# Reordered closing of the software pipeline: the last attention outputs and the last two feed-forward steps, with a new PSUM bank schedule

A Trainium2 kernel in raw Bass, reviewed for correctness before it was run.

## The reference

~~~python
import numpy as np
import jax
import jax.numpy as jnp
def _softmax(x, axis=-1):
    return jax.nn.softmax(x, axis=axis)
def _gelu(x):
    return jax.nn.gelu(x, approximate=True)
def _silu(x):
    return jax.nn.silu(x)
def _sigmoid(x):
    return jax.nn.sigmoid(x)
def _layernorm(x, axis=-1, eps=1e-05):
    m = jnp.mean(x, axis=axis, keepdims=True)
    v = jnp.var(x, axis=axis, keepdims=True)
    return (x - m) / jnp.sqrt(v + eps)
def _scatter_add(tgt, idx, src, axis=0):
    return tgt.at[idx].add(src)
def _segment_sum(src, seg, n):
    return jax.ops.segment_sum(src, seg, n)
kernel_name = 'mk_macaron_d1_jaxref_r8_618fbc'
def setup_inputs(seed: int=0):
    np.random.seed(seed)
    _w = jnp.asarray
    def _L0_attn_setup():
        import jax, jax.numpy as jnp
        import numpy as np
        B, L, D_MODEL = (4, 256, 128)
        N_HEADS, FEAT, HEAD_DIM = (16, 16, 64)
        CHUNK = 128
        EPS = 1e-12
        def taylor_exp(x):
            f = x.shape[-1]
            r2 = jnp.sqrt(jnp.asarray(2.0, x.dtype))
            rd = jnp.sqrt(jnp.asarray(float(f), x.dtype))
            rrd = jnp.sqrt(rd)
            x2 = (x[..., :, None] * x[..., None, :]).reshape(*x.shape[:-1], f * f) / r2
            ones = jnp.ones_like(x[..., :1])
            return jnp.concatenate([ones, x / rrd, x2 / rd], axis=-1)
        key = jax.random.key(seed)
        k1, k2, k3, k4, k5 = jax.random.split(key, 5)
        s = 0.02
        return {'hidden_states': jax.random.normal(k1, (B, L, D_MODEL), jnp.float32), 'Wq': jax.random.normal(k2, (N_HEADS * FEAT, D_MODEL), jnp.float32) * s, 'Wk': jax.random.normal(k3, (N_HEADS * FEAT, D_MODEL), jnp.float32) * s, 'Wv': jax.random.normal(k4, (N_HEADS * HEAD_DIM, D_MODEL), jnp.float32) * s, 'Wo': jax.random.normal(k5, (D_MODEL, N_HEADS * HEAD_DIM), jnp.float32) * s}
    _L0_attn_in = _L0_attn_setup()
    def _L0_ffn_setup():
        import jax, jax.numpy as jnp
        import numpy as np
        B, S, D = (4, 256, 128)
        P = 9
        DM = D // 4
        EPS = 1e-05
        def _mix(x, mix_kernel):
            xp = jnp.pad(x, ((0, 0), (1, 1), (0, 0)))
            return mix_kernel[0] * xp[:, :-2] + mix_kernel[1] * xp[:, 1:-1] + mix_kernel[2] * xp[:, 2:]
        def _layernorm(h, gamma, beta):
            mu = jnp.mean(h, axis=-1, keepdims=True)
            var = jnp.var(h, axis=-1, keepdims=True)
            return (h - mu) * jax.lax.rsqrt(var + EPS) * gamma + beta
        key = jax.random.key(seed)
        ks = jax.random.split(key, 12)
        sc_in = 1.0 / np.sqrt(D)
        sc_mid = 1.0 / np.sqrt(DM)
        return {'x': jax.random.normal(ks[0], (B, S, D), dtype=jnp.float32), 'mix_kernel': jax.random.normal(ks[1], (3, D), dtype=jnp.float32) * 0.5, 'W1': jax.random.normal(ks[2], (P, D, DM), dtype=jnp.float32) * sc_in, 'b1': jnp.zeros((P, DM), dtype=jnp.float32), 'W2': jax.random.normal(ks[3], (P, DM, D), dtype=jnp.float32) * sc_mid, 'b2': jnp.zeros((P, D), dtype=jnp.float32), 'Wo1': jax.random.normal(ks[4], (D, DM), dtype=jnp.float32) * sc_in, 'bo1': jnp.zeros((DM,), dtype=jnp.float32), 'Wo2': jax.random.normal(ks[5], (DM, P), dtype=jnp.float32) * sc_mid, 'bo2': jnp.zeros((P,), dtype=jnp.float32), 'gamma': jnp.ones((D,), dtype=jnp.float32), 'beta': jnp.zeros((D,), dtype=jnp.float32)}
    _L0_ffn_in = _L0_ffn_setup()
    _d = {'L0_attn_hidden_states': _L0_attn_in['hidden_states'], 'L0_attn_Wq': _L0_attn_in['Wq'], 'L0_attn_Wk': _L0_attn_in['Wk'], 'L0_attn_Wv': _L0_attn_in['Wv'], 'L0_attn_Wo': _L0_attn_in['Wo'], 'L0_ffn_mix_kernel': _L0_ffn_in['mix_kernel'], 'L0_ffn_W1': _L0_ffn_in['W1'], 'L0_ffn_b1': _L0_ffn_in['b1'], 'L0_ffn_W2': _L0_ffn_in['W2'], 'L0_ffn_b2': _L0_ffn_in['b2'], 'L0_ffn_Wo1': _L0_ffn_in['Wo1'], 'L0_ffn_bo1': _L0_ffn_in['bo1'], 'L0_ffn_Wo2': _L0_ffn_in['Wo2'], 'L0_ffn_bo2': _L0_ffn_in['bo2'], 'L0_ffn_gamma': _L0_ffn_in['gamma'], 'L0_ffn_beta': _L0_ffn_in['beta']}
    _x0 = _d['L0_attn_hidden_states']
    _d['L0_attn_hidden_states'] = jax.random.normal(jax.random.fold_in(jax.random.key(seed), 1), (8, 256, 128), dtype=_x0.dtype)
    del _x0
    return _d
def reference(L0_attn_hidden_states, L0_attn_Wq, L0_attn_Wk, L0_attn_Wv, L0_attn_Wo, L0_ffn_mix_kernel, L0_ffn_W1, L0_ffn_b1, L0_ffn_W2, L0_ffn_b2, L0_ffn_Wo1, L0_ffn_bo1, L0_ffn_Wo2, L0_ffn_bo2, L0_ffn_gamma, L0_ffn_beta):
    def _L0_attn_ref(hidden_states, Wq, Wk, Wv, Wo):
        import jax, jax.numpy as jnp
        import numpy as np
        B, L, D_MODEL = (4, 256, 128)
        N_HEADS, FEAT, HEAD_DIM = (16, 16, 64)
        CHUNK = 128
        EPS = 1e-12
        def taylor_exp(x):
            f = x.shape[-1]
            r2 = jnp.sqrt(jnp.asarray(2.0, x.dtype))
            rd = jnp.sqrt(jnp.asarray(float(f), x.dtype))
            rrd = jnp.sqrt(rd)
            x2 = (x[..., :, None] * x[..., None, :]).reshape(*x.shape[:-1], f * f) / r2
            ones = jnp.ones_like(x[..., :1])
            return jnp.concatenate([ones, x / rrd, x2 / rd], axis=-1)
        b, l, _ = hidden_states.shape
        q = (hidden_states @ Wq.T).reshape(b, l, N_HEADS, FEAT).transpose(0, 2, 1, 3)
        k = (hidden_states @ Wk.T).reshape(b, l, N_HEADS, FEAT).transpose(0, 2, 1, 3)
        v = (hidden_states @ Wv.T).reshape(b, l, N_HEADS, HEAD_DIM).transpose(0, 2, 1, 3)
        qf = taylor_exp(q)
        kf = taylor_exp(k)
        De = qf.shape[-1]
        n = l // CHUNK
        qc = jnp.moveaxis(qf.reshape(b, N_HEADS, n, CHUNK, De), 2, 0)
        kc = jnp.moveaxis(kf.reshape(b, N_HEADS, n, CHUNK, De), 2, 0)
        vc = jnp.moveaxis(v.reshape(b, N_HEADS, n, CHUNK, HEAD_DIM), 2, 0)
        mask = jnp.tril(jnp.ones((CHUNK, CHUNK), qf.dtype))
        def step(carry, xs):
            S, z = carry
            qi, ki, vi = xs
            attn = jnp.einsum('bhid,bhjd->bhij', qi, ki) * mask
            num = jnp.einsum('bhij,bhje->bhie', attn, vi) + jnp.einsum('bhid,bhde->bhie', qi, S)
            den = attn.sum(-1) + jnp.einsum('bhid,bhd->bhi', qi, z)
            yi = num / (den[..., None] + EPS)
            S = S + jnp.einsum('bhjd,bhje->bhde', ki, vi)
            z = z + ki.sum(2)
            return ((S, z), yi)
        S0 = jnp.zeros((b, N_HEADS, De, HEAD_DIM), qf.dtype)
        z0 = jnp.zeros((b, N_HEADS, De), qf.dtype)
        _, ys = jax.lax.scan(step, (S0, z0), (qc, kc, vc))
        y = jnp.moveaxis(ys, 0, 2).reshape(b, N_HEADS, l, HEAD_DIM)
        y = y.transpose(0, 2, 1, 3).reshape(b, l, N_HEADS * HEAD_DIM)
        return y @ Wo.T
    def _L0_ffn_ref(x, mix_kernel, W1, b1, W2, b2, Wo1, bo1, Wo2, bo2, gamma, beta):
        import jax, jax.numpy as jnp
        import numpy as np
        B, S, D = (4, 256, 128)
        P = 9
        DM = D // 4
        EPS = 1e-05
        def _mix(x, mix_kernel):
            xp = jnp.pad(x, ((0, 0), (1, 1), (0, 0)))
            return mix_kernel[0] * xp[:, :-2] + mix_kernel[1] * xp[:, 1:-1] + mix_kernel[2] * xp[:, 2:]
        def _layernorm(h, gamma, beta):
            mu = jnp.mean(h, axis=-1, keepdims=True)
            var = jnp.var(h, axis=-1, keepdims=True)
            return (h - mu) * jax.lax.rsqrt(var + EPS) * gamma + beta
        x_mixed = _mix(x, mix_kernel)
        h = jnp.einsum('bsd,pdm->bspm', x_mixed, W1) + b1
        stacked_paths = jnp.einsum('bspm,pmd->bspd', h, W2) + b2
        scores = jnp.tanh(x_mixed @ Wo1 + bo1) @ Wo2 + bo2
        idx = jnp.argmax(scores, axis=-1)
        weights = jax.nn.one_hot(idx, P, dtype=stacked_paths.dtype)
        collapsed = jnp.einsum('bspd,bsp->bsd', stacked_paths, weights)
        return _layernorm(x + collapsed, gamma, beta)
    x = L0_attn_hidden_states
    x = x + 0.5 * _L0_ffn_ref(_layernorm(x, axis=-1), L0_ffn_mix_kernel, L0_ffn_W1, L0_ffn_b1, L0_ffn_W2, L0_ffn_b2, L0_ffn_Wo1, L0_ffn_bo1, L0_ffn_Wo2, L0_ffn_bo2, L0_ffn_gamma, L0_ffn_beta)
    x = x + _L0_attn_ref(_layernorm(x, axis=-1), L0_attn_Wq, L0_attn_Wk, L0_attn_Wv, L0_attn_Wo)
    x = x + 0.5 * _L0_ffn_ref(_layernorm(x, axis=-1), L0_ffn_mix_kernel, L0_ffn_W1, L0_ffn_b1, L0_ffn_W2, L0_ffn_b2, L0_ffn_Wo1, L0_ffn_bo1, L0_ffn_Wo2, L0_ffn_bo2, L0_ffn_gamma, L0_ffn_beta)
    return x
_drawn_inputs = setup_inputs
def setup_inputs(seed=0):
    import zlib
    import numpy as np
    out = dict(_drawn_inputs(seed))
    spreads = {'L0_ffn_b1': (0.0, 0.1),
     'L0_ffn_b2': (0.0, 0.1),
     'L0_ffn_bo1': (0.0, 0.1),
     'L0_ffn_bo2': (0.0, 0.1),
     'L0_ffn_gamma': (1.0, 0.2),
     'L0_ffn_beta': (0.0, 0.1)}
    factors = {'L0_attn_Wq': 6.984, 'L0_attn_Wk': 7.061}
    for name, (base, spread) in spreads.items():
        noise = np.random.default_rng([zlib.crc32(name.encode()), seed]).standard_normal(out[name].shape)
        drawn = base * np.exp(spread * noise) if base else spread * noise
        out[name] = jnp.asarray(drawn.astype(out[name].dtype))
    for name, factor in factors.items():
        out[name] = (out[name] * factor).astype(out[name].dtype)
    return out
~~~

## The kernel before

This version passed the check below.

Parts that the change does not touch are left out, as marked.

~~~python
from contextlib import ExitStack
import concourse.bass as bass
from concourse import mybir
F32 = mybir.dt.float32
BF16 = mybir.dt.bfloat16
ALU = mybir.AluOpType
ACT = mybir.ActivationFunctionType
AX = mybir.AxisListType
P = 128
NSEQ, L, D = 8, 256, 128
NT = L // P
HEADS, FEAT, HD = 16, 16, 64
GROUP = 4
NG = HEADS // GROUP
HALF = HD // 2
PATHS, DM = 9, 32
HID = PATHS * DM
LAST = NSEQ + 2
SLAB = 4
KCH = (PATHS + HID) // 3
QSLOT = (0, 0, 0, 1, 1, 2)
KSLOT = (0, 1, 2, 0, 1, 0)
NSLOT = len(QSLOT)
STACK_COUNT = 16 * 2 * NSLOT
EPS_LN = 1e-5
EPS_DEN = 1e-12
FULL = ["fxt", "v1", "th", "v3", "sc", "h0", "h1", "h2", "h3", "ht0", "ht1", "ht2", "ht3", "b0", "b1",
        "w2", "o", "axt", "q", "k", "v0", "v2"]
CLOSING = [(NSEQ + 1, n) for n in ("fxt", "th", "sc", "b0", "b1", "h1", "o", "h0", "ht1", "ht0")] + \
    [(LAST, "fxt"), (NSEQ + 1, "w2")] + [(LAST, n) for n in ("th", "h2", "sc", "h3", "ht2", "ht3", "w2")]
FIRST = ["fxt", "th", "sc", "bias", "h0", "h1", "ht0", "ht1", "w2", "wq", "wk", "wv0", "wv1",
         "axt", "q", "k", "v0", "v2", "wo0", "wo1"]
BANK = {"fxt": 0, "v1": 1, "th": 2, "v3": 0, "sc": 1, "h0": 2, "h1": 0, "h2": 1, "h3": 2,
        "ht0": 0, "ht1": 1, "ht2": 2, "ht3": 0, "b0": 1, "b1": 2, "w2": 0, "o": 1, "axt": 2,
        "q": 0, "k": 1, "v0": 2, "v2": 1,
        "wq": 1, "wk": 2, "wv0": 0, "wv1": 1, "bias": 0, "wo0": 0, "wo1": 2}
CLOSING_BANK = {(NSEQ + 1, "w2"): 1, (LAST, "h2"): 0, (LAST, "ht2"): 1, (LAST, "w2"): 2}
NBANK = 3
FIRST_LOOP = 3
DVE_STEPS = 11
POOL_STEPS = 9
def in_loop(t):
    return not isinstance(t, int)
def ends(t):
    return not isinstance(t, int) or 2 <= t < LAST
def attends(t):
    return not isinstance(t, int) or 1 <= t <= NSEQ
def prepares(t):
    return not isinstance(t, int) or t < NSEQ
def tiles(t):
    if not isinstance(t, int) or FIRST_LOOP <= t < NSEQ:
        return slice(0, SLAB)
    return slice(NT, SLAB) if t in (NSEQ, LAST) else slice(0, NT)
def scaled_on_vector(t):
    return isinstance(t, int) and (t == 0 or t >= LAST)
def tile_range(t):
    return range(tiles(t).start, tiles(t).stop)
def order(t):
    if isinstance(t, int) and t == 0:
        return FIRST
    dropped = [f"{h}{j}" for h in ("h", "ht") for j in range(SLAB) if j not in tile_range(t)]
    if not ends(t):
        dropped += ["b0", "b1", "o"]
    if not attends(t):
        dropped += ["v1", "v3"]
    if not prepares(t):
        dropped += ["axt", "q", "k", "v0", "v2"]
    return [n for n in FULL if n not in dropped]
def on_bank(names, b):
    return sum(BANK[n] == b for n in names)
def fills_before_step(b, t):
    n = 0
    for u in range(FIRST_LOOP if not isinstance(t, int) else t):
        n += on_bank(order(u), b)
    return n if isinstance(t, int) else (t - FIRST_LOOP) * on_bank(FULL, b) + n
def fills_before(name, t):
    if isinstance(t, int) and t > NSEQ:
        banks = [CLOSING_BANK.get(use, BANK[use[1]]) for use in CLOSING]
        i = CLOSING.index((t, name))
        return banks[i], fills_before_step(banks[i], NSEQ + 1) + banks[:i].count(banks[i])
    b = BANK[name]
    return b, fills_before_step(b, t) + on_bank(order(t)[:order(t).index(name)], b)
def fills_through_last_out(t):
    b = BANK["o"]
    after = ["axt", "q", "k", "v0", "v2"] if prepares(t - 1) else []
    return b, fills_before_step(b, t) - on_bank(after, b)
def macaron(nc, x_d, wq_d, wk_d, wv_d, wo_d, mix_d, w1_d, b1_d, w2_d, b2_d, wo1_d, bo1_d, wo2_d, bo2_d,
            gamma_d, beta_d, out_d):
    with ExitStack() as ctx:
        def sb(name, shape, dt=F32):
            return ctx.enter_context(nc.sbuf_tensor(name, shape, dt))
        def ps(name, shape):
            return ctx.enter_context(nc.psum_tensor(name, shape, F32))
        def sem(name):
            return ctx.enter_context(nc.semaphore(name))
        ident = sb("ident", [P, P])
        causal = sb("causal", [P, P])
        head_row = sb("head_row", [P, NG, HALF])
# ... lines 99 to 128 left out
        X = sb("X", [P, SLAB, D])
# ... lines 130 to 160 left out
        V = sb("V", [P, NT, HEADS * HD])
        A = [sb(f"A{i}", [P, 4, GROUP, P]) for i in range(2)]
# ... lines 163 to 169 left out
        S = ps("S", [P, 3, 512])
        N = ps("N", [P, 512])
        Dn = ps("Dn", [P, 512])
        G = [ps(f"G{i}", [P, 512]) for i in range(NBANK)]
# ... lines 174 to 312 left out
        def _(pool):
# ... lines 314 to 367 left out
            def attention_constants():
# ... lines 369 to 382 left out
                for c in range(3):
                    select(v, ALU.not_equal, 1.0, -NG * c, [[-1, NG], [-HALF, GROUP], [0, HALF]], 1,
                           const_ready if c == 2 else None)
            def residual(t):
                j = tiles(t)
                if isinstance(t, int) and t == 0:
# ... lines 389 to 400 left out
            def sum_keys(t, g):
# ... lines 402 to 405 left out
                pool.tensor_tensor(a[:, 3, :, :], a[:, 2, :, :], a[:, 0, :, :], ALU.add).then_inc(sum_ready, 1)
            def keep_residuals(t):
                if ends(t):
                    if not (isinstance(t, int) and t == 2):
                        b, n = fills_through_last_out(t)
                        wait_apart(pool, (emptied[b], n))
                    link.then(pool.tensor_scalar(x_res[:, :, :], x_kept[:, :, :], 1.0, 1.0, ALU.mult, ALU.mult))
                    pool.sem_inc(x_res_ready, 1)
                if attends(t):
                    wait_apart(pool, (x_new_ready, 2 * t - 1))
                    pool.tensor_scalar(x_kept[:, :, :], x_new[:, 0:NT, :], 1.0, 1.0, ALU.mult, ALU.mult)\
                        .then_inc(kept_ready, 1)
            def cut_inverse(seq):
                wait_apart(pool, (rden_ready, seq + 1))
                for i, (src, dst) in enumerate(((rden, rden_rest), (rden_rest, rden_parts))):
# ... lines 421 to 429 left out
            def second_parts(t):
                for i in range(2):
                    b, n = fills_before("qk"[i], t)
                    waits = [(emptied[b], n + 1)]
                    if not (isinstance(t, int) and t == 0):
                        waits.append((stack_loaded, STACK_COUNT * t))
                    wait_apart(pool, *waits)
                    pool.tensor_scalar(parts[:, i, 1, :], rest[:, i, :], 1.0, 1.0, ALU.mult, ALU.mult)\
                        .then_inc(part_ready[1], 1)
            def step(t):
                residual(t)
                if isinstance(t, int) and t == 0:
                    attention_constants()
                keep_residuals(t)
                if ends(t):
                    cut_inverse(t - 2)
                if isinstance(t, int) and t > NSEQ:
                    if t < LAST:
                        input_scaling(t + 1)
                    output_scaling(t)
                    return
                if attends(t):
                    off_diagonal(t, 0)
                    sum_keys(t, 0)
                output_scaling(t)
                if attends(t):
                    off_diagonal(t, 1)
                    sum_keys(t, 1)
                if prepares(t):
                    inverse_std(a_moments, a_rstd, a_moments_ready, a_rstd_ready, t, slice(0, NT))
                if attends(t):
                    off_diagonal(t, 2)
                    sum_keys(t, 2)
                input_scaling(t + 1)
                if attends(t):
                    off_diagonal(t, 3)
                if prepares(t):
                    second_parts(t)
                if attends(t):
                    sum_keys(t, 3)
            input_scaling(0)
            constants()
            step(0)
            for t in range(1, FIRST_LOOP):
                step(t)
            first = link.n
            with pool.Fori(FIRST_LOOP, NSEQ) as t:
                link.base, link.n = (t - FIRST_LOOP) * POOL_STEPS + first, 0
                step(t)
                assert link.n == POOL_STEPS
            link.base, link.n = first + POOL_STEPS * (NSEQ - FIRST_LOOP), 0
            for t in range(NSEQ, LAST + 1):
                step(t)
        @block.scalar
        def _(act):
            def copy(out, src):
                return act.activation(out, src, ACT.Copy)
            def take_weights(*names):
                for name in names:
                    g_, done = await_filled(act, name)
                    src = g_[:, :]
                    if name in ("wq", "wk"):
                        dst, src = {"wq": wqT, "wk": wkT}[name][:, :, :, :], by_feature(g_)
                    elif name in ("wv0", "wv1"):
                        i = int(name[2])
# ... lines 495 to 499 left out
            for signal in (squared[0], squared[1], num_ready, den_ready):
                act.sem_inc(signal, 1)
            def norm_in(t):
                act.wait_ge(in_rstd, t + 1)
                for j in tile_range(t):
# ... lines 505 to 507 left out
            def transposed_slab(t):
                g_, done = await_filled(act, "fxt", t)
                if not (isinstance(t, int) and t == 0):
                    act.wait_ge(xm_ready, t)
                else:
                    act.wait_ge(zeros_ready, 1)
                s = slice(tiles(t).start // NT, tiles(t).stop // NT)
                copy(xT[:, s, 1:L + 1], g_[:, :].rearrange("p (s t) -> p s t", s=NT)[:, s, :]).then_inc(done, 1)
            def tanh(t):
                g_, done = await_filled(act, "th", t)
                if isinstance(t, int) and t == 0:
                    act.wait_ge(gate_loaded, 16 * 3)
                rows = slice(DM * tiles(t).start, DM * tiles(t).stop)
                act.activation(th[rows, :], g_[rows, 0:P], ACT.Tanh, bias=bo1[rows, 0:1]).then_inc(done, 1)
            def hidden_transposed(t, j):
                g_, done = await_filled(act, f"ht{j}", t)
                copy(hT[0:KCH, j, :], g_[0:KCH, 0:3 * P]).then_inc(done, 1)
            def square(t, g):
                n = (t - 1) * NG + g
                a = A[g % 2]
                for p, (dst, src) in enumerate(((a[:, 0, :, :], S[:, 0, :].rearrange("p (h q) -> p h q", h=GROUP)),
# ... lines 529 to 533 left out
                    act.activation(dst, src, ACT.Square, bias=1.0, scale=0.25).then_inc(squared[p], 1)
            def take_num(seq, g):
                act.wait_ge(av_done, seq * NG + g + 1)
                if g % 2 == 0 and ends(seq + 1):
                    b, n = fills_before(f"b{g // 2}", seq + 1)
                    act.wait_ge(emptied[b], n + 1)
                copy(num[:, g, :, :], N[:, :].rearrange("p (e q) -> p e q", e=2)).then_inc(num_ready, 1)
            def take_den(seq):
                act.wait_ge(av_done, (seq + 1) * NG)
                act.activation(den[:, :], Dn[:, 0:L], ACT.Identity, bias=eps[:, 0:1]).then_inc(den_ready, 1)
            def first_parts(t):
# ... lines 545 to 550 left out
                g_, done = await_filled(act, f"v{i}", t)
                copy(V[:, i // 2, 512 * (i % 2):512 * (i % 2) + 512], g_[:, :]).then_inc(done, 1)
            def step(t):
                first = isinstance(t, int) and t == 0
                transposed_slab(t)
                if ends(t):
                    take_den(t - 2)
                if attends(t):
                    take_value(t, 1)
                tanh(t)
                if ends(t):
                    take_num(t - 2, 3)
                if isinstance(t, int) and t == NSEQ + 1:
                    hidden_transposed(t, 1)
                    hidden_transposed(t, 0)
                    return
                if attends(t):
                    take_value(t, 3)
                    square(t, 0)
                for j in tile_range(t):
                    hidden_transposed(t, j)
                if first:
                    take_weights("wq", "wk", "wv0", "wv1")
                if attends(t):
                    square(t, 1)
                    take_num(t - 1, 0)
                    square(t, 2)
                if prepares(t):
                    g_, done = await_filled(act, "axt", t)
                    copy(xaT[:, :], g_[:, 0:L]).then_inc(done, 1)
                if attends(t):
# ... lines 582 to 588 left out
                    take_value(t, 0)
                if attends(t):
                    take_num(t - 1, 2)
                if prepares(t):
                    take_value(t, 2)
                if first:
                    take_weights("wo0", "wo1")
            step(0)
            for t in range(1, FIRST_LOOP):
                step(t)
            with act.Fori(FIRST_LOOP, NSEQ) as t:
                step(t)
            for t in range(NSEQ, LAST + 1):
                step(t)
        @block.vector
        def _(dve):
            link = Chain(dve, dve_step)
            def statistics(src, st, mo, tiles, signal):
                for i in tiles:
                    ins = dve.bn_stats(st[:, i, :], src[:, i, :])
                link.mark(ins)
                wait_apart(dve, (link.sem, link.base + link.n))
                for i in tiles:
                    ins = dve.bn_aggr(mo[:, i, :], st[:, i, :])
                ins.then_inc(signal, 1)
            def normalise(dst, src, mo, rs, tiles):
# ... lines 615 to 617 left out
                return ins
            def norm_in_statistics(t):
                if not (isinstance(t, int) and t > NSEQ):
                    dve.wait_ge(x_loaded, 16 * t + 16)
                if not isinstance(t, int) or t > 2:
                    b, n = fills_before("o", t - 1)
                    dve.wait_ge(emptied[b], n + 1)
                statistics(X, stats, moments, tile_range(t), in_moments)
            def norm_in(t):
                dve.wait_ge(in_rstd, t + 1)
                normalise(xn, X, moments, rstd, tile_range(t)).then_inc(xn_ready, 1)
            def mix_tokens(t):
                b, n = fills_before("fxt", t)
                dve.wait_ge(emptied[b], n + 1)
                if isinstance(t, int) and t == 0:
                    dve.wait_ge(mix_loaded, 16)
# ... lines 634 to 637 left out
                dve.scalar_tensor_tensor(xm[:, s, :], xT[:, s, 2:L + 2], mix[:, 2:3], xm[:, s, :],
                                         ALU.mult, ALU.add).then_inc(xm_ready, 1)
            def choose_path(t):
                g_, done = await_filled(dve, "sc", t)
                j = tiles(t)
                n = j.stop - j.start
                if isinstance(t, int) and t == 0:
                    dve.wait_ge(gate_loaded, 16 * 3)
                dve.tensor_tensor(score[:, j, :], g_[:, 0:n * PATHS].rearrange("p (a b) -> p a b", b=PATHS),
                                  bo2[:, j, :], ALU.add).then_inc(done, 1)
                dve.wait_ge(done, fills_before("sc", t)[1] + 1)
                link.then(dve.tensor_reduce(best[:, j], score[:, j, :], AX.X, ALU.max))
                wide = best[:, j].unsqueeze(2).to_broadcast([P, n, PATHS])
# ... lines 651 to 654 left out
            def bias_rows():
                g_, done = await_filled(dve, "bias")
                dve.tensor_tensor(w2[0:PATHS, 0, :], g_[0:PATHS, 0:D], b2[:, :], ALU.add).then_inc(done, 1)
            def mask_hidden(t, j):
                g_, done = await_filled(dve, f"h{j}", t)
                dve.tensor_tensor(hm[:, j, PATHS:].rearrange("p (a b) -> p a b", b=DM),
# ... lines 661 to 678 left out
            def scale_out(t, half):
# ... lines 680 to 688 left out
                if half == 0 and not (isinstance(t, int) and t == 0):
                    dve.wait_ge(kept_ready, min(t, NSEQ) if isinstance(t, int) else t)
                if half == 1 and isinstance(t, int) and t >= NSEQ:
                    dve.wait_ge(stored, 16 * (NSEQ - 3 if t == NSEQ else NSEQ - 1))
                for i in range(j.start, j.stop):
                    ins = dve.scalar_tensor_tensor(x_new[:, i, :], zn[:, i, :], z_rstd[:, i:i + 1], xb[:, i, :],
# ... lines 695 to 699 left out
            def norm_seq(t):
                dve.wait_ge(a_rstd_ready, t + 1)
                normalise(xa, x_new, a_moments, a_rstd, range(NT)).then_inc(xa_ready, 1)
            def split_rest(t):
                for i, name in enumerate("qk"):
# ... lines 705 to 713 left out
            def mask_diagonal(t, g):
# ... lines 715 to 720 left out
                dve.scalar_tensor_tensor(a, a, 1.0, causal[:, :].unsqueeze(1).to_broadcast([P, 2 * GROUP, P]),
                                         ALU.add, ALU.mult).then_inc(diag_ready, 1)
            def invert_den(seq):
                dve.wait_ge(den_ready, seq + 2)
                dve.reciprocal(rden[:, :], den[:, :]).then_inc(rden_ready, 1)
            def divide(t, i):
                g_, done = await_filled(dve, f"b{i}", t)
                dve.wait_ge(num_ready, (t - 2) * NG + 2 * i + 3)
                wide = g_[:, :].rearrange("p (g q) -> p g q", g=2).unsqueeze(2).to_broadcast([P, 2, 2, L])
                dve.tensor_tensor(yT[:, 2 * i:2 * i + 2, :, :], num[:, 2 * i:2 * i + 2, :, :], wide,
                                  ALU.mult).then_inc(done, 1)
            def add_attention(t):
                g_, done = await_filled(dve, "o", t)
                dve.wait_ge(x_res_ready, t - 1)
                dve.wait_ge(xb_ready, t + 1)
                j = slice(0, NT) if isinstance(t, int) and t == NSEQ else slice(NT, SLAB)
                dve.tensor_tensor(X[:, j, :], g_[:, 0:L].rearrange("p (a b) -> p a b", b=D),
                                  x_res[:, :, :], ALU.add).then_inc(done, 1)
            def step(t):
                mix_tokens(t)
                if isinstance(t, int) and t == NSEQ + 1:
                    ending_step(t)
                    return
                if ends(t):
                    invert_den(t - 2)
                choose_path(t)
                if isinstance(t, int) and t == 0:
                    bias_rows()
                for j in tile_range(t):
                    mask_hidden(t, j)
                if attends(t):
                    mask_diagonal(t, 0)
                if ends(t):
                    divide(t, 0)
                    divide(t, 1)
                add_paths(t)
                centre_out(t)
                if attends(t):
                    mask_diagonal(t, 1)
                scale_out(t, 0)
                if prepares(t):
                    norm_seq_statistics(t)
                scale_out(t, 1)
                if prepares(t):
                    norm_seq(t)
                if attends(t):
                    mask_diagonal(t, 2)
                if ends(t):
                    add_attention(t)
                norm_in_statistics(t + 1)
                if prepares(t):
                    split_rest(t)
                if attends(t):
                    mask_diagonal(t, 3)
                if prepares(t):
                    third_parts(t)
            def ending_step(t):
                invert_den(t - 2)
                choose_path(t)
                divide(t, 0)
                divide(t, 1)
                mask_hidden(t, 1)
                mask_hidden(t, 0)
                add_attention(t)
                norm_in_statistics(t + 1)
                norm_in(t + 1)
                mix_tokens(t + 1)
                add_paths(t)
                centre_out(t)
            def last_step(t):
                choose_path(t)
                mask_hidden(t, 2)
                mask_hidden(t, 3)
                scale_out(t - 1, 0)
                scale_out(t - 1, 1)
                add_paths(t)
                centre_out(t)
                scale_out(t, 0)
                scale_out(t, 1)
            norm_in_statistics(0)
            norm_in(0)
            step(0)
            for t in range(1, FIRST_LOOP):
                step(t)
            first = link.n
            with dve.Fori(FIRST_LOOP, NSEQ) as t:
                link.base, link.n = (t - FIRST_LOOP) * DVE_STEPS + first, 0
                step(t)
                assert link.n == DVE_STEPS, link.n
            link.base, link.n = first + DVE_STEPS * (NSEQ - FIRST_LOOP), 0
            step(NSEQ)
            step(NSEQ + 1)
            last_step(LAST)
        @block.tensor
        def _(pe):
            pe.wait_ge(ident_ready, 1)
            def transpose_weights(*names):
                for name in names:
                    i = 4 * int(name[2]) if len(name) == 3 else 0
                    if name[1] == "o":
                        pe.wait_ge(wo_loaded, 16 * 2)
                        sources = [wo_in[:, c % 2, c // 2, :] for c in range(i, i + 4)]
                    else:
                        pe.wait_ge(qkv_loaded, 16 * 3)
                        sources = {"wq": [wq_in[:, c, :] for c in range(2)],
                                   "wk": [wk_in[:, c, :] for c in range(2)],
                                   "wv": [wv_in[:, c, :] for c in range(i, i + 4)]}[name[0:2]]
                    g_, done = await_bank(pe, name)
                    for c, src in enumerate(sources):
                        mm = pe.transpose(g_[:, P * c:P * (c + 1)], src, ident[:, :])
                    mm.then_inc(done, 1)
            def path_biases():
                pe.wait_ge(diag_weights_ready, 1)
                pe.wait_ge(bias_loaded, 16 * 3)
                g_, done = await_bank(pe, "bias")
                for c in range(3):
                    mm = pe.matmul(g_[0:PATHS, 0:D], b1_diag[:, c, :], w2_paths[:, c, :], start=(c == 0),
                                   stop=(c == 2))
                mm.then_inc(done, 1)
            def transpose_slab(t):
                pe.wait_ge(xn_ready, t + 1)
                g_, done = await_bank(pe, "fxt", t)
                for j in tile_range(t):
                    mm = pe.transpose(g_[:, P * j:P * (j + 1)], xn[:, j, :], ident[:, :])
                mm.then_inc(done, 1)
            xm_tiles = xm[:, :, :].rearrange("p s t -> p (s t)")
            def gate_hidden(t):
                if isinstance(t, int) and t == 0:
                    pe.wait_ge(ffn_loaded, 16 * 2)
                pe.wait_ge(xm_ready, t + 1)
                g_, done = await_bank(pe, "th", t, known=True)
                for j in tile_range(t):
                    mm = pe.matmul(g_[DM * j:DM * (j + 1), 0:P], wo1[:, :], xm_tiles[:, P * j:P * (j + 1)],
                                   start=True, stop=True, skip_group_check=True)
                mm.then_inc(done, 1)
            def gate_scores(t):
                b, n = fills_before("th", t)
                pe.wait_ge(emptied[b], n + 1)
                if isinstance(t, int) and t == 0:
                    pe.wait_ge(diag_weights_ready, 1)
                g_, done = await_bank(pe, "sc", t, known=True)
                j = tiles(t)
                rows = slice(DM * j.start, DM * j.stop)
                pe.matmul(g_[:, 0:PATHS * (j.stop - j.start)], th[rows, :],
                          wo2_diag[rows, j, :].rearrange("p j a -> p (j a)"), start=True, stop=True)\
                    .then_inc(done, 1)
            def path_hidden(t, j):
                g_, done = await_bank(pe, f"h{j}", t, known=(j == 0))
                pe.matmul(g_[:, 0:HID], xm_tiles[:, P * j:P * (j + 1)], w1[:, :, :].rearrange("p a b -> p (a b)"),
                          start=True, stop=True).then_inc(done, 1)
# ... lines 871 to 878 left out
            def path_out(t):
                if isinstance(t, int) and t == 0:
                    b, n = fills_before("bias", 0)
                    pe.wait_ge(emptied[b], n + 1)
                    pe.wait_ge(w2_loaded, 16 * 2)
                g_, done = await_bank(pe, "w2", t)
                for j in tile_range(t):
                    if not in_loop(t):
                        b, n = fills_before(f"ht{j}", t)
                        pe.wait_ge(emptied[b], n + 1)
                    for c in range(3):
                        mm = pe.matmul(g_[:, D * j:D * (j + 1)], hT[0:KCH, j, P * c:P * (c + 1)], w2[0:KCH, c, :],
                                       start=(c == 0), stop=(c == 2))
                mm.then_inc(done, 1)
            def scores(t, g):
                n = (t - 1) * NG + g
# ... lines 895 to 899 left out
                for h, a in enumerate(at):
                    mm = pe.matmul(S[:, 0, P * h:P * (h + 1)], ks[:, a + P:a + L], qs[:, a + P:a + L],
                                   start=True, stop=True)
                mm.then_inc(s_filled[0], 1)
                for h, a in enumerate(at):
                    mm = pe.matmul(S[:, 1 + h // 2, L * (h % 2):L * (h % 2 + 1)], ks[:, a:a + P], qs[:, a:a + L],
                                   start=True, stop=True)
                mm.then_inc(s_filled[1], 1)
            def values(seq, g):
                n = seq * NG + g
                if isinstance(n, int) and n == 0:
# ... lines 911 to 914 left out
                if g == 0 and not in_loop(seq):
                    pe.wait_ge(den_ready, seq + 1)
                    for name in ("v0", "v2"):
                        b = BANK[name]
                        pe.wait_ge(emptied[b], fills_before_step(b, seq + 1))
                a = A[g % 2]
                for e in range(2):
# ... lines 922 to 929 left out
                for j in range(GROUP):
                    mm = pe.matmul(Dn[HALF * j:HALF * (j + 1), 0:L], head_row[:, g, :], a[:, 1:4:2, j, :],
                                   start=(g == 0), stop=(g == NG - 1), skip_group_check=True)
                mm.then_inc(av_done, 1)
            def spread_den(t, i):
                if i == 0:
                    pe.wait_ge(rden_parts_ready, t - 1)
                g_, done = await_bank(pe, f"b{i}", t)
                for k in range(2):
                    mm = pe.matmul(g_[:, L * k:L * (k + 1)], pick_row[:, 2 * i + k, :], rden_parts[:, :], start=True,
                                   stop=True)
                mm.then_inc(done, 1)
            def project_out(t):
                g_, done = await_bank(pe, "o", t)
                for i in range(NT):
                    for c in range(2 * NG):
                        if i == 0 and c % NG == 0 and not (in_loop(t) and c == 0):
                            b, n = fills_before(f"b{c // NG}", t)
                            pe.wait_ge(emptied[b], n + 1)
                        mm = pe.matmul(g_[:, D * i:D * (i + 1)], yT[:, c // 2, c % 2, P * i:P * (i + 1)],
                                       woT[:, c, :], start=(c == 0), stop=(c == 2 * NG - 1))
                mm.then_inc(done, 1)
            def transpose_seq(t):
                pe.wait_ge(xa_ready, t + 1)
                g_, done = await_bank(pe, "axt", t, known=True)
                for i in range(NT):
                    mm = pe.transpose(g_[:, P * i:P * (i + 1)], xa[:, i, :], ident[:, :])
                mm.then_inc(done, 1)
            def project_qk(t):
                b, n = fills_before("axt", t)
                pe.wait_ge(emptied[b], n + 1)
                for name, w in (("q", wqT), ("k", wkT)):
                    g_, done = await_bank(pe, name, t, known=(name == "q"))
                    for c in range(2):
                        mm = pe.matmul(g_[:, L * c:L * (c + 1)], w[:, c, :, :].rearrange("p f r -> p (f r)"),
                                       xaT[:, :], start=True, stop=True)
                    mm.then_inc(done, 1)
            def project_v(t, i):
                g_, done = await_bank(pe, f"v{i}", t, known=(i == 3))
                pe.matmul(g_[:, :], xaT[:, P * (i // 2):P * (i // 2 + 1)],
                          wvT[:, 512 * (i % 2):512 * (i % 2) + 512], start=True, stop=True).then_inc(done, 1)
            def step(t):
                first = isinstance(t, int) and t == 0
                transpose_slab(t)
                if ends(t):
                    values(t - 2, 3)
                if attends(t):
                    project_v(t, 1)
                gate_hidden(t)
                if attends(t):
                    project_v(t, 3)
                gate_scores(t)
                if isinstance(t, int) and t == NSEQ + 1:
                    ending_step(t)
                    return
                if first:
                    path_biases()
                scores_before = tiles(t).stop - (1 if len(tile_range(t)) > NT else 2)
                for j in tile_range(t):
                    if attends(t) and j == scores_before:
                        scores(t, 0)
                    path_hidden(t, j)
                for j in tile_range(t):
                    transpose_hidden(t, j)
                if ends(t):
                    spread_den(t, 0)
                    spread_den(t, 1)
                path_out(t)
                if first:
                    transpose_weights("wq", "wk", "wv0", "wv1")
                if attends(t):
                    scores(t, 1)
                    values(t - 1, 0)
                    scores(t, 2)
                if ends(t):
                    project_out(t)
                if attends(t):
                    values(t - 1, 1)
                if prepares(t):
                    transpose_seq(t)
                if attends(t):
                    scores(t, 3)
                if prepares(t):
                    project_qk(t)
                if attends(t):
                    values(t - 1, 2)
                if prepares(t):
                    project_v(t, 0)
                    project_v(t, 2)
                if first:
                    transpose_weights("wo0", "wo1")
            def ending_step(t):
                spread_den(t, 0)
                spread_den(t, 1)
                path_hidden(t, 1)
                project_out(t)
                path_hidden(t, 0)
                transpose_hidden(t, 1)
                transpose_hidden(t, 0)
                transpose_slab(t + 1)
                path_out(t)
            def last_step(t):
                gate_hidden(t)
                path_hidden(t, 2)
                gate_scores(t)
                path_hidden(t, 3)
                transpose_hidden(t, 2)
                transpose_hidden(t, 3)
                path_out(t)
            step(0)
            for t in range(1, FIRST_LOOP):
                step(t)
            with pe.Fori(FIRST_LOOP, NSEQ) as t:
                step(t)
            step(NSEQ)
            step(NSEQ + 1)
            last_step(LAST)
_INS = ["L0_attn_hidden_states", "L0_attn_Wq", "L0_attn_Wk", "L0_attn_Wv", "L0_attn_Wo", "L0_ffn_mix_kernel",
        "L0_ffn_W1", "L0_ffn_b1", "L0_ffn_W2", "L0_ffn_b2", "L0_ffn_Wo1", "L0_ffn_bo1", "L0_ffn_Wo2",
        "L0_ffn_bo2", "L0_ffn_gamma", "L0_ffn_beta"]
def kernel(**inputs):
    import numpy as _np
    import concourse.bacc as _bacc
    from concourse import mybir as _mybir
    from concourse.bass_utils import run_bass_kernel_spmd as _run
    nc = _bacc.Bacc("TRN2", target_bir_lowering=False, num_devices=1)
    arrays, args = {}, []
    for name in _INS:
        a = _np.ascontiguousarray(inputs[name])
        arrays[f"in_{name}_dram"] = a
        args.append(nc.dram_tensor(f"in_{name}_dram", a.shape, _mybir.dt.from_np(a.dtype), kind="ExternalInput").ap())
    args.append(nc.dram_tensor("out_0_dram", (NSEQ, L, D), _mybir.dt.float32, kind="ExternalOutput").ap())
# ... lines 1062 to 1065 left out
~~~

## The change

After the loop, the closing work used to run as two further pipeline steps plus a last step. It is now one hand-ordered sequence per engine, so that the attention output of sequence 6, the denominators of sequence 7 and the feed-forward work of steps 9 and 10 overlap more closely. `CLOSING` and `CLOSING_BANK` list all twenty remaining uses of the three shared PSUM banks. `project_out` is split by row tile so that a transpose can go between its halves, and Vector takes over the input normalisation of step 9.

~~~diff
--- before.py
+++ after.py
@@ -25,17 +25,20 @@
 EPS_LN = 1e-5
 EPS_DEN = 1e-12
 FULL = ["fxt", "v1", "th", "v3", "sc", "h0", "h1", "h2", "h3", "ht0", "ht1", "ht2", "ht3", "b0", "b1",
         "w2", "o", "axt", "q", "k", "v0", "v2"]
-CLOSING = [(NSEQ + 1, n) for n in ("fxt", "th", "sc", "b0", "b1", "h1", "o", "h0", "ht1", "ht0")] + \
-    [(LAST, "fxt"), (NSEQ + 1, "w2")] + [(LAST, n) for n in ("th", "h2", "sc", "h3", "ht2", "ht3", "w2")]
+CLOSING = [(NSEQ, "o"), (NSEQ + 1, "b0"), (NSEQ + 1, "b1"), (NSEQ + 1, "o"), (NSEQ + 1, "fxt")] + \
+    [(NSEQ + 1, n) for n in ("th", "h0", "sc", "h1")] + [(LAST, "fxt"), (NSEQ + 1, "ht0"), (NSEQ + 1, "ht1")] + \
+    [(LAST, n) for n in ("th", "h2", "sc", "h3")] + [(NSEQ + 1, "w2")] + [(LAST, n) for n in ("ht2", "ht3", "w2")]
+CLOSING_BANK = (1, 2, 0, 1, 2,
+                0, 2, 1, 0, 1, 2, 0,
+                1, 2, 0, 1, 0, 2, 1, 0)
 FIRST = ["fxt", "th", "sc", "bias", "h0", "h1", "ht0", "ht1", "w2", "wq", "wk", "wv0", "wv1",
          "axt", "q", "k", "v0", "v2", "wo0", "wo1"]
 BANK = {"fxt": 0, "v1": 1, "th": 2, "v3": 0, "sc": 1, "h0": 2, "h1": 0, "h2": 1, "h3": 2,
         "ht0": 0, "ht1": 1, "ht2": 2, "ht3": 0, "b0": 1, "b1": 2, "w2": 0, "o": 1, "axt": 2,
         "q": 0, "k": 1, "v0": 2, "v2": 1,
         "wq": 1, "wk": 2, "wv0": 0, "wv1": 1, "bias": 0, "wo0": 0, "wo1": 2}
-CLOSING_BANK = {(NSEQ + 1, "w2"): 1, (LAST, "h2"): 0, (LAST, "ht2"): 1, (LAST, "w2"): 2}
 NBANK = 3
 FIRST_LOOP = 3
 DVE_STEPS = 11
 POOL_STEPS = 9
@@ -51,17 +54,19 @@
     if not isinstance(t, int) or FIRST_LOOP <= t < NSEQ:
         return slice(0, SLAB)
     return slice(NT, SLAB) if t in (NSEQ, LAST) else slice(0, NT)
 def scaled_on_vector(t):
-    return isinstance(t, int) and (t == 0 or t >= LAST)
+    return isinstance(t, int) and (t == 0 or t > NSEQ)
 def tile_range(t):
     return range(tiles(t).start, tiles(t).stop)
 def order(t):
     if isinstance(t, int) and t == 0:
         return FIRST
     dropped = [f"{h}{j}" for h in ("h", "ht") for j in range(SLAB) if j not in tile_range(t)]
     if not ends(t):
-        dropped += ["b0", "b1", "o"]
+        dropped += ["b0", "b1"]
+    if not ends(t) or (isinstance(t, int) and t == NSEQ):
+        dropped += ["o"]
     if not attends(t):
         dropped += ["v1", "v3"]
     if not prepares(t):
         dropped += ["axt", "q", "k", "v0", "v2"]
@@ -73,18 +78,20 @@
     for u in range(FIRST_LOOP if not isinstance(t, int) else t):
         n += on_bank(order(u), b)
     return n if isinstance(t, int) else (t - FIRST_LOOP) * on_bank(FULL, b) + n
 def fills_before(name, t):
-    if isinstance(t, int) and t > NSEQ:
-        banks = [CLOSING_BANK.get(use, BANK[use[1]]) for use in CLOSING]
+    if isinstance(t, int) and (t, name) in CLOSING:
         i = CLOSING.index((t, name))
-        return banks[i], fills_before_step(banks[i], NSEQ + 1) + banks[:i].count(banks[i])
+        b = CLOSING_BANK[i]
+        return b, fills_before_step(b, NSEQ + 1) + CLOSING_BANK[:i].count(b)
     b = BANK[name]
     return b, fills_before_step(b, t) + on_bank(order(t)[:order(t).index(name)], b)
 def fills_through_last_out(t):
+    if isinstance(t, int):
+        b, n = fills_before("o", t - 1)
+        return b, n + 1
     b = BANK["o"]
-    after = ["axt", "q", "k", "v0", "v2"] if prepares(t - 1) else []
-    return b, fills_before_step(b, t) - on_bank(after, b)
+    return b, fills_before_step(b, t) - on_bank(["axt", "q", "k", "v0", "v2"], b)
 def macaron(nc, x_d, wq_d, wk_d, wv_d, wo_d, mix_d, w1_d, b1_d, w2_d, b2_d, wo1_d, bo1_d, wo2_d, bo2_d,
             gamma_d, beta_d, out_d):
     with ExitStack() as ctx:
         def sb(name, shape, dt=F32):
@@ -442,13 +449,8 @@
                     attention_constants()
                 keep_residuals(t)
                 if ends(t):
                     cut_inverse(t - 2)
-                if isinstance(t, int) and t > NSEQ:
-                    if t < LAST:
-                        input_scaling(t + 1)
-                    output_scaling(t)
-                    return
                 if attends(t):
                     off_diagonal(t, 0)
                     sum_keys(t, 0)
                 output_scaling(t)
@@ -459,9 +461,10 @@
                     inverse_std(a_moments, a_rstd, a_moments_ready, a_rstd_ready, t, slice(0, NT))
                 if attends(t):
                     off_diagonal(t, 2)
                     sum_keys(t, 2)
-                input_scaling(t + 1)
+                if not (isinstance(t, int) and t == NSEQ):
+                    input_scaling(t + 1)
                 if attends(t):
                     off_diagonal(t, 3)
                 if prepares(t):
                     second_parts(t)
@@ -477,10 +480,17 @@
                 link.base, link.n = (t - FIRST_LOOP) * POOL_STEPS + first, 0
                 step(t)
                 assert link.n == POOL_STEPS
             link.base, link.n = first + POOL_STEPS * (NSEQ - FIRST_LOOP), 0
-            for t in range(NSEQ, LAST + 1):
-                step(t)
+            step(NSEQ)
+            cut_inverse(NSEQ - 1)
+            input_scaling(NSEQ + 1)
+            keep_residuals(NSEQ + 1)
+            residual(NSEQ + 1)
+            input_scaling(LAST)
+            output_scaling(NSEQ + 1)
+            residual(LAST)
+            output_scaling(LAST)
         @block.scalar
         def _(act):
             def copy(out, src):
                 return act.activation(out, src, ACT.Copy)
@@ -559,12 +569,8 @@
                     take_value(t, 1)
                 tanh(t)
                 if ends(t):
                     take_num(t - 2, 3)
-                if isinstance(t, int) and t == NSEQ + 1:
-                    hidden_transposed(t, 1)
-                    hidden_transposed(t, 0)
-                    return
                 if attends(t):
                     take_value(t, 3)
                     square(t, 0)
                 for j in tile_range(t):
@@ -597,10 +603,20 @@
             for t in range(1, FIRST_LOOP):
                 step(t)
             with act.Fori(FIRST_LOOP, NSEQ) as t:
                 step(t)
-            for t in range(NSEQ, LAST + 1):
-                step(t)
+            step(NSEQ)
+            t = NSEQ + 1
+            take_den(NSEQ - 1)
+            take_num(NSEQ - 1, 3)
+            transposed_slab(t)
+            tanh(t)
+            transposed_slab(LAST)
+            hidden_transposed(t, 0)
+            hidden_transposed(t, 1)
+            tanh(LAST)
+            hidden_transposed(LAST, 2)
+            hidden_transposed(LAST, 3)
         @block.vector
         def _(dve):
             link = Chain(dve, dve_step)
             def statistics(src, st, mo, tiles, signal):
@@ -737,11 +753,8 @@
                 dve.tensor_tensor(X[:, j, :], g_[:, 0:L].rearrange("p (a b) -> p a b", b=D),
                                   x_res[:, :, :], ALU.add).then_inc(done, 1)
             def step(t):
                 mix_tokens(t)
-                if isinstance(t, int) and t == NSEQ + 1:
-                    ending_step(t)
-                    return
                 if ends(t):
                     invert_den(t - 2)
                 choose_path(t)
                 if isinstance(t, int) and t == 0:
@@ -764,40 +777,42 @@
                 if prepares(t):
                     norm_seq(t)
                 if attends(t):
                     mask_diagonal(t, 2)
-                if ends(t):
-                    add_attention(t)
-                norm_in_statistics(t + 1)
+                if not (isinstance(t, int) and t == NSEQ):
+                    if ends(t):
+                        add_attention(t)
+                    norm_in_statistics(t + 1)
                 if prepares(t):
                     split_rest(t)
                 if attends(t):
                     mask_diagonal(t, 3)
                 if prepares(t):
                     third_parts(t)
-            def ending_step(t):
-                invert_den(t - 2)
-                choose_path(t)
+            def closing_steps():
+                t = NSEQ + 1
+                invert_den(NSEQ - 1)
+                add_attention(NSEQ)
+                norm_in_statistics(t)
                 divide(t, 0)
                 divide(t, 1)
+                norm_in(t)
+                mix_tokens(t)
+                add_attention(t)
+                norm_in_statistics(LAST)
+                choose_path(t)
+                norm_in(LAST)
+                mask_hidden(t, 0)
                 mask_hidden(t, 1)
-                mask_hidden(t, 0)
-                add_attention(t)
-                norm_in_statistics(t + 1)
-                norm_in(t + 1)
-                mix_tokens(t + 1)
-                add_paths(t)
-                centre_out(t)
-            def last_step(t):
-                choose_path(t)
-                mask_hidden(t, 2)
-                mask_hidden(t, 3)
-                scale_out(t - 1, 0)
-                scale_out(t - 1, 1)
-                add_paths(t)
-                centre_out(t)
-                scale_out(t, 0)
-                scale_out(t, 1)
+                mix_tokens(LAST)
+                choose_path(LAST)
+                mask_hidden(LAST, 2)
+                mask_hidden(LAST, 3)
+                for u in (t, LAST):
+                    add_paths(u)
+                    centre_out(u)
+                    scale_out(u, 0)
+                    scale_out(u, 1)
             norm_in_statistics(0)
             norm_in(0)
             step(0)
             for t in range(1, FIRST_LOOP):
@@ -808,10 +823,9 @@
                 step(t)
                 assert link.n == DVE_STEPS, link.n
             link.base, link.n = first + DVE_STEPS * (NSEQ - FIRST_LOOP), 0
             step(NSEQ)
-            step(NSEQ + 1)
-            last_step(LAST)
+            closing_steps()
         @block.tensor
         def _(pe):
             pe.wait_ge(ident_ready, 1)
             def transpose_weights(*names):
@@ -938,18 +952,22 @@
                 for k in range(2):
                     mm = pe.matmul(g_[:, L * k:L * (k + 1)], pick_row[:, 2 * i + k, :], rden_parts[:, :], start=True,
                                    stop=True)
                 mm.then_inc(done, 1)
-            def project_out(t):
-                g_, done = await_bank(pe, "o", t)
-                for i in range(NT):
-                    for c in range(2 * NG):
-                        if i == 0 and c % NG == 0 and not (in_loop(t) and c == 0):
-                            b, n = fills_before(f"b{c // NG}", t)
-                            pe.wait_ge(emptied[b], n + 1)
-                        mm = pe.matmul(g_[:, D * i:D * (i + 1)], yT[:, c // 2, c % 2, P * i:P * (i + 1)],
-                                       woT[:, c, :], start=(c == 0), stop=(c == 2 * NG - 1))
-                mm.then_inc(done, 1)
+            def project_out(t, i):
+                if i == 0:
+                    g_, done = await_bank(pe, "o", t)
+                else:
+                    b = fills_before("o", t)[0]
+                    g_, done = G[b], filled[b]
+                for c in range(2 * NG):
+                    if i == 0 and c % NG == 0 and not (in_loop(t) and c == 0):
+                        b, n = fills_before(f"b{c // NG}", t)
+                        pe.wait_ge(emptied[b], n + 1)
+                    mm = pe.matmul(g_[:, D * i:D * (i + 1)], yT[:, c // 2, c % 2, P * i:P * (i + 1)],
+                                   woT[:, c, :], start=(c == 0), stop=(c == 2 * NG - 1))
+                if i == NT - 1:
+                    mm.then_inc(done, 1)
             def transpose_seq(t):
                 pe.wait_ge(xa_ready, t + 1)
                 g_, done = await_bank(pe, "axt", t, known=True)
                 for i in range(NT):
@@ -978,11 +996,8 @@
                 gate_hidden(t)
                 if attends(t):
                     project_v(t, 3)
                 gate_scores(t)
-                if isinstance(t, int) and t == NSEQ + 1:
-                    ending_step(t)
-                    return
                 if first:
                     path_biases()
                 scores_before = tiles(t).stop - (1 if len(tile_range(t)) > NT else 2)
                 for j in tile_range(t):
@@ -1000,10 +1015,11 @@
                 if attends(t):
                     scores(t, 1)
                     values(t - 1, 0)
                     scores(t, 2)
-                if ends(t):
-                    project_out(t)
+                if ends(t) and not (isinstance(t, int) and t == NSEQ):
+                    project_out(t, 0)
+                    project_out(t, 1)
                 if attends(t):
                     values(t - 1, 1)
                 if prepares(t):
                     transpose_seq(t)
@@ -1017,34 +1033,40 @@
                     project_v(t, 0)
                     project_v(t, 2)
                 if first:
                     transpose_weights("wo0", "wo1")
-            def ending_step(t):
+            def closing_steps():
+                t = NSEQ + 1
+                values(NSEQ - 1, 3)
+                project_out(NSEQ, 0)
+                project_out(NSEQ, 1)
                 spread_den(t, 0)
                 spread_den(t, 1)
+                project_out(t, 0)
+                transpose_slab(t)
+                project_out(t, 1)
+                gate_hidden(t)
+                path_hidden(t, 0)
+                gate_scores(t)
                 path_hidden(t, 1)
-                project_out(t)
-                path_hidden(t, 0)
+                transpose_slab(LAST)
+                transpose_hidden(t, 0)
                 transpose_hidden(t, 1)
-                transpose_hidden(t, 0)
-                transpose_slab(t + 1)
+                gate_hidden(LAST)
+                path_hidden(LAST, 2)
+                gate_scores(LAST)
+                path_hidden(LAST, 3)
                 path_out(t)
-            def last_step(t):
-                gate_hidden(t)
-                path_hidden(t, 2)
-                gate_scores(t)
-                path_hidden(t, 3)
-                transpose_hidden(t, 2)
-                transpose_hidden(t, 3)
-                path_out(t)
+                transpose_hidden(LAST, 2)
+                transpose_hidden(LAST, 3)
+                path_out(LAST)
             step(0)
             for t in range(1, FIRST_LOOP):
                 step(t)
             with pe.Fori(FIRST_LOOP, NSEQ) as t:
                 step(t)
             step(NSEQ)
-            step(NSEQ + 1)
-            last_step(LAST)
+            closing_steps()
 _INS = ["L0_attn_hidden_states", "L0_attn_Wq", "L0_attn_Wk", "L0_attn_Wv", "L0_attn_Wo", "L0_ffn_mix_kernel",
         "L0_ffn_W1", "L0_ffn_b1", "L0_ffn_W2", "L0_ffn_b2", "L0_ffn_Wo1", "L0_ffn_bo1", "L0_ffn_Wo2",
         "L0_ffn_bo2", "L0_ffn_gamma", "L0_ffn_beta"]
 def kernel(**inputs):
~~~

## The check

The check is the build for the chip, then a run in the instruction-level simulator with its race detector on. The run must end, and the outputs must be finite and agree with the reference within bounds. The ways it can end:

A. it passes
B. a data race: two accesses to the same memory (SBUF, PSUM or DRAM) that nothing orders, a PSUM bank conflict among them
C. a semaphore race: a wait that different increments can meet, or an increment or clear that is not ordered with a wait and can change what the wait sees
D. deadlock or hang: instructions wait on each other for ever, whether the build finds the cycle, the simulator stops, or the run times out
E. NaN or inf turns up in an output or on the way
F. wrong values: finite, but they differ from the reference by more than the check allows
G. a read of memory that was never written or still holds another tile's data, or an access out of bounds
H. the build refuses the kernel: no space, an operand or instruction that the hardware rules do not allow, or a check of the builder such as low-precision accumulation
I. the chip stops the program with an error

## The review, before the run

**Bank schedule against PE order.** PE's `closing_steps` issues o8, b0, b1, o9, fxt9, th9, h0, sc9, h1, fxt10, ht0, ht1, th10, h2, sc10, h3, w2(9), ht2, ht3, w2(10). That is exactly `CLOSING`, and the tuple has 20 entries. `order(8)` drops "o", so `fills_before_step(b, NSEQ + 1)` does not count o8 twice.

Emptying order per bank:
- Bank 0: b1 DVE, th9 ACT, h1 DVE, ht1 ACT, sc10, w2(9) and w2(10) DVE.
- Bank 1: o8, o9, sc9 DVE, fxt10 and th10 ACT, h3 DVE, ht3 ACT.
- Bank 2: b0 DVE, fxt9 ACT, h0 DVE, ht0 ACT, h2 DVE, ht2 ACT.

Each consumer's program order agrees with these lists.

**Deadlock walk.**
- values(7,3) → take_den(7) (`av_done` 32) → invert_den(7) (`den_ready` 9) → cut_inverse(7) → spread_den(9) (`rden_parts_ready` 8) → divides. The divides wait for `num_ready` 31 and 33; one initial increment plus 32 copies reaches 33.
- add_attention(8) needs `x_res_ready` 7 and `xb_ready` 9, both from Pool step 8. Statistics(9) then feed input_scaling(9).
- add_attention(9) needs `x_res_ready` 8 and `xb_ready` 10. Pool reaches both before input_scaling(10), which itself needs statistics(10).
- path_out(9) waits for sc10 to be emptied. DVE does choose_path(10) before add_paths(9), so no cycle forms.

**Buffers reused.**
- `yT`: divide(9) follows add_attention(8), which waited for all of project_out(8).
- `den`: take_den(7) follows take_num(7,2), whose wait for b1(8) to be emptied puts it after invert_den(6).
- `rden_parts`: cut_inverse(7) no longer follows keep_residuals(9). Its `rden_ready` wait still places it after divide(8), hence after spread_den(8).
- `x_res`: keep_residuals(9) waits for o8 to be emptied through the new `fills_through_last_out`.
- `X`, `xn`, `xT`, `xm`, `hm`, `hT`: step 9 uses slots 0–1 and step 10 uses slots 2–3.
- `x_new`: the order of scale_out calls and the `kept_ready` and `stored` waits are unchanged.

**Split project_out.** Group 0 closes with `stop` before transpose_slab(9) writes another bank. The Trainium skill's PSUM page says a starting matmul clears accumulation bits over the whole bank but leaves the data, so the second half does not harm the finished first half. `filled` is raised only after the second half. In the loop the two halves stay adjacent.

**Doubtful place 1: `known=True`.** gate_scores(9) writes bank 1 after o9. Its explicit wait on tanh says nothing about add_attention(9). If `known` always dropped the bank wait, this would be a race. The passing version had the same exposure: sc(10) followed w2(9) on bank 1, and axt(0) followed wk on bank 2, with no other ordering. So `known` evidently drops the wait only inside the loop, as the neighbouring `in_loop` tests do. The other known uses here are ordered anyway: th9 by DVE order, h0 and th10 through mix_tokens, sc10 through ACT order.

**Doubtful place 2, least trusted: norm_in(9).** DVE now does it, and ACT step 8 must no longer do it. The ACT call is in lines not shown. If it remained, ACT would wait for `in_rstd` 10 before its own take_den(7), which is a cycle. The old predicate `t == 0 or t >= LAST` matched the Vector cases {0, 10}. Its `>=` also covers argument 11 from old ACT step 10. The new `t > NSEQ` matches {0, 9, 10}. The hidden call is very probably guarded by `scaled_on_vector(t + 1)`, and `xn_ready` then rises once per step.

**Loop counts.** With a symbolic `t` every new guard is true, so `DVE_STEPS` and `POOL_STEPS` hold. Loop fills are unchanged. The arithmetic in the loop is unchanged too.

Chances: A 84%, B 5%, C 2%, D 5%, E 0.5%, F 1.5%, G 0.5%, H 1%, I 0.5%.

Forecast: A.

## The result

The version passed the check.

## Which parts matter

Each of these was run through the same check:

- the change without its part at lines 29 to 55 (from `CLOSING = [(NSEQ + 1, n) for n in ("fxt", "th", "sc", "b0", "b1", "h1"`) of the kernel before: was refused by the build ("ValueError: 'o' is not in list /   line 484, in _: keep_residuals(NSEQ + 1) /   line 414, in keep_residuals: b, n = fills_through_last_out(t)")

## Why

The run passed with the race detector on. The notes below say what carries it, with counts worked out from the code.

**Fill numbers.** Summing `on_bank(order(u), b)` over steps 0 to 8 gives 59, 62 and 54 fills on banks 0, 1 and 2 before the closing list. The first closing use, `(NSEQ, "o")`, is therefore preceded by 62 fills on bank 1. This holds only because `order(8)` no longer lists "o":

`if not ends(t) or (isinstance(t, int) and t == NSEQ):`

Had "o" stayed there, the base would read 63. Waits of the form `emptied[b], n + 1` on bank 1 would then ask for one more than had happened, which should hang (not run).

The one partial run shows the other half of this pairing. With lines 29 to 55 left as before, `CLOSING` has no `(8, "o")`, so `fills_before` falls through to `order(t).index(name)`. The build stopped with `'o' is not in list`, reached from `keep_residuals(NSEQ + 1)` through `fills_through_last_out`.

**Fill order.** PE's `closing_steps` issues the twenty uses in the order of `CLOSING`. On each bank, every emptying engine's own order also agrees. DVE on bank 0, for example, runs divide(9,1), mask_hidden(9,1), choose_path(10), add_paths(9), add_paths(10).

**The split projection.** On PE, `transpose_slab(t)` stands between `project_out(t, 0)` and `project_out(t, 1)`. On DVE, `norm_in(t)` stands before `add_attention(t)`. With those two DVE calls exchanged, DVE would wait for a fill signalled only after PE's `transpose_slab(9)`, and PE would wait for `xn_ready` from DVE's later `norm_in(9)`: a deadlock (not run). The second half's `start=(c == 0)` does not harm the first half. By the Trainium skill's PSUM page, a starting matmul clears the bank's accumulation bits and leaves the data.

**Pool's scaling for step 9.** In Pool's step 8, `input_scaling(t + 1)` came before `off_diagonal(t, 3)` and `sum_keys(t, 3)`. DVE's statistics(9) now follow `invert_den(NSEQ - 1)`, which needs all 32 value groups, including values(7,3). That group reads `a[:, 1:4:2, j, :]`, of which `sum_keys(8, 3)` writes the part at index 3. Without the new `t == NSEQ` guard, Pool would wait ahead of the work it must supply (not run).

**Normalisation of step 9.** DVE calls `norm_in(t)` itself, matching `return isinstance(t, int) and (t == 0 or t > NSEQ)`. A second copy left on ACT's step 8 would wait for `in_rstd` 10 before ACT's own `take_den(NSEQ - 1)`, on which that value depends (not run).

**gate_scores(9).** `sc` takes bank 1 after `o` of step 9. The explicit tanh wait does not cover `add_attention(9)`, so the order must come from `await_bank`, even with `known=True`.

**Not settled.** The bodies of `await_bank`, `input_scaling` and ACT's use of `scaled_on_vector` are left out. That `known` drops the wait only inside the loop is inferred from the passing runs. The partial run removed the tables and the predicate together and stopped at build, so it says nothing of the predicate or of the individual bank choices.

## On a chip

No chip run is shown, so neither the result on silicon nor any gain in time is known. The Trainium skill's PSUM page says that two engines in one bank and quadrant at once raise an error and can corrupt data. On the three shared banks the `filled` and `emptied` counts, with a few other waits, keep them apart; that rests on the code and the simulator's race detector.

## The review in hindsight

The forecast was right. What decided it was matching PE's twenty issues against `CLOSING` one by one, then listing each bank's emptying engines and checking their program order, together with the note that `order(8)` drops "o". The partial run shows that the new `order` does not build with the old tables.

The treatment of `known=True` was sound. It found the one use in the closing, `gate_scores(9)`, that no other wait covers. It then closed the doubt with the earlier passing version, where `sc` of step 10 followed `w2` of step 9 on bank 1 with the same exposure. It was also fair to call the `norm_in(9)` guard an inference, since ACT's call is left out.

Two gaps are real but small. The review never worked out the fill bases (59, 62, 54), though its reading that `order(8)` drops "o" was enough to show that o8 is not counted twice. And its deadlock walk starts after step 8: it did not say why Pool's `input_scaling(9)` had to leave that step, although leaving it ahead of `sum_keys(8, 3)` would by the code close a cycle.

## What to carry to other kernels

When fill numbers are computed from a list of uses, moving a use from one step to another must change both the list it leaves and the list it joins; here restoring the old tables but not the old `order` stopped the build. Compare the list with the producer's issue order, then check each bank's consumers in their own program order. When work is moved later on one engine, look on every other engine for a wait on it that still stands before something the moved work needs.
